# Decoder layer: selective state-space scan, windowed attention, top-two expert feed-forward

A Trainium2 kernel in raw Bass, and a series of changes to it. Each change is traced through the code, then its result is given.

The kernel loads all weights except `w_dt` once and then handles the batch in groups of four sequences. Each group runs a normalisation, projections, a convolution and a state-space scan over channels of 128 rows, then windowed attention sequence by sequence, then a routed feed-forward. In the scan the scalar engine makes decays in four PSUM banks, the gpsimd and vector engines work in an eight-slot `ring`, and the tensor engine sums the slots, while the step sizes of the next channel are prepared inside the current one. Large intermediates overlay one `shared` buffer. Every order between engines comes from named semaphores, most with running targets, and some begin at a count set by `dve.sem_inc`.

## The inputs

The reference program's inputs, by name, type and shape:

~~~text
x: float32 [64, 128, 512]
ctx_2048: float32 [64, 128, 512]
L0_attn_in_proj_w: float32 [2048, 512]
L0_attn_conv_w: float32 [1024, 1, 4]
L0_attn_conv_b: float32 [1024]
L0_attn_x_proj_w: float32 [160, 1024]
L0_attn_dt_proj_w: float32 [1024, 128]
L0_attn_dt_proj_b: float32 [1024]
L0_attn_A_log: float32 [1024, 16]
L0_attn_D: float32 [1024]
L0_attn_out_proj_w: float32 [512, 1024]
L0_xattn_w_in: float32 [384, 128]
L0_xattn_b_in: float32 [384]
L0_xattn_w_out: float32 [128, 128]
L0_xattn_b_out: float32 [128]
L0_xattn_w_ct: float32 [128, 128]
L0_xattn_b_ct: float32 [128]
L0_ffn_router_w: float32 [8, 512]
L0_ffn_down_w: float32 [8, 16, 512]
L0_ffn_up_w: float32 [8, 512, 16]
~~~

## The kernel

This version passes the check below.

~~~python
import concourse.bass as bass
from concourse import mybir
from contextlib import ExitStack
def decoder_layer(nc, x_d, ctx_d, w_in_d, conv_w_d, conv_b_d, w_xt_d, w_xbc_d, w_dt_d, dt_b_d, a_log_d,
                  d_skip_d, w_outp_d, w_qk_d, b_qk_d, w_v_d, b_v_d, w_o_d, b_o_d, w_ct_d, b_ct_d,
                  w_router_d, w_down_d, w_up_d, ident_d, ident_bf_d, band_d, stack_d, den_d, iota_d, out_d):
    F32, BF, U32 = mybir.dt.float32, mybir.dt.bfloat16, mybir.dt.uint32
    ALU, ACT, AX = mybir.AluOpType, mybir.ActivationFunctionType, mybir.AxisListType
    P = 128
    B, T, H = x_d.shape
    GB = 4
    NG = B // GB
    NT = GB * T
    KH = H // P
    I = w_outp_d.shape[1] * P
    NI = I // P
    N = a_log_d.shape[2]
    KC = conv_w_d.shape[2]
    NHEAD, DH = 8, 16
    NJ = 2
    NE = w_router_d.shape[2]
    EPS = 1e-5
    NB4 = H // P
    WIN = 2 * P
    RING = 8
    DAR = 4
    POOL_C = (1, 4, 7, 10, 12)
    NPC = len(POOL_C)
    NDC = N - NPC
    LAG = 3
    stack = ExitStack()
    with stack:
        def sb(name, shape, dt=F32):
            return stack.enter_context(nc.sbuf_tensor(name, shape, dt))
        def sem(name):
            return stack.enter_context(nc.semaphore(name))
        w_in = sb("w_in", [P, KH, 2 * I])
        conv_w = sb("conv_w", [P, NI, KC])
        conv_b = sb("conv_b", [P, NI])
        w_xt = sb("w_xt", [P, NI, P])
        w_xbc = sb("w_xbc", [P, NI, 96])
        dt_b = sb("dt_b", [P, NI])
        a_neg = sb("a_neg", [P, NI, N])
        d_skip = sb("d_skip", [P, NI])
        w_outp = sb("w_outp", [P, NI, H])
        w_qk = sb("w_qk", [P, 4, P])
        b_qk = sb("b_qk", [P, 4])
        w_v = sb("w_v", [P, P])
        b_v = sb("b_v", [P, NJ])
        w_o = sb("w_o", [P, NJ, P])
        b_o = sb("b_o", [P, 1])
        w_ct = sb("w_ct", [P, P])
        b_ct = sb("b_ct", [P, 1])
        w_router = sb("w_router", [P, KH, NE])
        w_down = sb("w_down", [P, KH, P])
        w_up = sb("w_up", [P, H])
        ident = sb("ident", [P, P])
        ident_bf = sb("ident_bf", [P, P], BF)
        band = sb("band", [P, 2, WIN], BF)
        stack3 = sb("stack3", [96, 32], BF)
        den_sel = sb("den_sel", [P, P])
        iota = sb("iota", [P, NE])
        neg_half = sb("neg_half", [P, GB])
        held = sb("held", [P, 1])
        x = sb("x", [P, GB, H])
        u = sb("u", [P, NI, NT])
        gate = sb("gate", [P, NI, NT])
        ring = sb("ring", [P, RING, NT])
        delta = sb("delta", [P, 2, NT])
        du = sb("du", [P, 2, NT])
        soft = sb("soft", [P, NT])
        tmp = sb("tmp", [P, NT])
        y_tmp = sb("y_tmp", [P, NT])
        ts = sb("ts", [P, NT])
        w_dt = sb("w_dt", [P, 2, P])
        ln_st = sb("ln_st", [P, GB, 6])
        ln_mv = sb("ln_mv", [P, GB, 2])
        ln_rs = sb("ln_rs", [P, GB])
        shared = sb("shared", [P, 32 * NT])
        def part(at, *dims):
            size = 1
            for d in dims:
                size *= d
            v = shared[:, at:at + size]
            if len(dims) == 1:
                return v
            names = "abcd"[:len(dims)]
            return v.rearrange("p (" + " ".join(names) + ") -> p " + " ".join(names),
                               **dict(zip(names, dims)))
        bc = part(0, 2 * N, NT)
        xn = part(0, GB, H)
        xt = part(2048, KH, NT)
        hc0 = part(4096, 2, NT)
        probs = part(0, NB4, 2, 4, WIN)
        qk = part(8192, 4, H)
        o_sb = part(10240, NJ, H)
        rden = part(11264, NJ, H)
        relu_o = part(12288, H)
        xb = part(12800, H)
        enc = part(13312, H)
        v_aug = part(13824, NB4, NHEAD, 32)
        nmax = part(14848, NB4, NJ, P)
        act_e = part(4096, NT)
        gated = part(4608, NT)
        g_rep = part(5120, GB, NE, 16)
        small = part(6000, 16 * 32)
        bc_hi = ring[0:96, 0, 0:NT // 2].bitcast(BF)
        bc_mid = ring[0:96, 1, 0:NT // 2].bitcast(BF)
        bc_r1 = ring[0:96, 2, :]
        bc_r2 = ring[0:96, 3, :]
        bc_st = ring[0:96, 4, 0:NT // 2].bitcast(BF)
        ps = stack.enter_context(nc.psum_tensor("ps", [P, 8, 512], F32))
        w_loaded = sem("w_loaded")
        x_in, x_out, enc_in = sem("x_in"), sem("x_out"), sem("enc_in")
        dtw_in = [sem("dtw_in_even"), sem("dtw_in_odd")]
        const_done, setup_done, a_exp = sem("const_done"), sem("setup_done"), sem("a_exp")
        bo_ps, bo_done = sem("bo_ps"), sem("bo_done")
        ln_stat, ln_aggr, ln_eps, ln_rstd, ln_out = (sem("ln_stat"), sem("ln_aggr"), sem("ln_eps"),
                                                     sem("ln_rstd"), sem("ln_out"))
        xt_ps, xt_done = sem("xt_ps"), sem("xt_done")
        hin_ps, gin_ps, tap3_done, tap_done, conv_done, u_done, gate_done = (
            sem("hin_ps"), sem("gin_ps"), sem("tap3_done"), sem("tap_done"), sem("conv_done"),
            sem("u_done"), sem("gate_done"))
        ts_ps, ts_done, bc_ps, split_done = sem("ts_ps"), sem("ts_done"), sem("bc_ps"), sem("split_done")
        rep_ps, rep_a, rep_v = sem("rep_ps"), sem("rep_a"), sem("rep_v")
        da_zeroed = sem("da_zeroed")
        dt_ps, sp_abs, sp_exp, sp_ln, sp_r, sp_c, sp_d, relu_dt, dt_done, du_done = (
            sem("dt_ps"), sem("sp_abs"), sem("sp_exp"), sem("sp_ln"), sem("sp_r"), sem("sp_c"),
            sem("sp_d"), sem("relu_dt"), sem("dt_done"), sem("du_done"))
        da_done, dbx_done, h_done, hcd_done, hcp_done, hc_used = (
            sem("da_done"), sem("dbx_done"), sem("h_done"), sem("hcd_done"), sem("hcp_done"), sem("hc_used"))
        y_sum, y_done, outp_ps, x1_done = sem("y_sum"), sem("y_done"), sem("outp_ps"), sem("x1_done")
        att_zero = sem("att_zero")
        xb_done, qk_ps, qk_done, v_ps, v_done = (sem("xb_done"), sem("qk_ps"), sem("qk_done"),
                                                 sem("v_ps"), sem("v_done"))
        s_ps, max_done, shift_ps, q_done = sem("s_ps"), sem("max_done"), sem("shift_ps"), sem("q_done")
        st_ps, p_done, o_ps, o_done = sem("st_ps"), sem("p_done"), sem("o_ps"), sem("o_done")
        den_ps, rden_done, on_done, wo_ps = sem("den_ps"), sem("rden_done"), sem("on_done"), sem("wo_ps")
        relu_done, enc_used, ct_ps, x2_done = (sem("relu_done"), sem("enc_used"), sem("ct_ps"),
                                               sem("x2_done"))
        down_ps, act_done, logit_ps, small_done, lexp_done, grep_done, gt_ps, gated_done = (
            sem("down_ps"), sem("act_done"), sem("logit_ps"), sem("small_done"), sem("lexp_done"),
            sem("grep_done"), sem("gt_ps"), sem("gated_done"))
        gate_step, up_ps, x3_done = sem("gate_step"), sem("up_ps"), sem("x3_done")
        H0 = DAR
        U0 = RING
        NSMALL = 13
        resident = [(w_in, w_in_d), (conv_w, conv_w_d), (conv_b, conv_b_d), (w_xt, w_xt_d),
                    (w_xbc, w_xbc_d), (dt_b, dt_b_d), (a_neg, a_log_d), (d_skip, d_skip_d),
                    (w_outp, w_outp_d), (w_qk, w_qk_d), (b_qk, b_qk_d), (w_v, w_v_d), (b_v, b_v_d),
                    (w_o, w_o_d), (b_o, b_o_d), (w_ct, w_ct_d), (b_ct, b_ct_d), (w_router, w_router_d),
                    (w_down, w_down_d), (w_up, w_up_d), (ident, ident_d), (ident_bf, ident_bf_d),
                    (band, band_d), (stack3, stack_d), (den_sel, den_d), (iota, iota_d)]
        ALL_W = 16 * len(resident)
        def window(blk):
            lo = 64 if blk == 0 else 0
            hi = WIN - 64 if blk == NB4 - 1 else WIN
            return lo, hi, blk * P - 64 + lo
        block = stack.enter_context(nc.Block())
        @block.sync
        def _(sp):
            for dst, src in resident:
                sp.dma_start(dst[:], src).then_inc(w_loaded, 16)
            with sp.Fori(0, NG) as g:
                sp.wait_ge(x_out, g * 16)
                sp.dma_start(x[:], x_d[bass.ds(g * GB, GB)].rearrange("b t h -> t b h")).then_inc(x_in, 16)
                with sp.Fori(0, NI // 2) as m:
                    for p in range(2):
                        c = g * NI + m * 2 + p
                        sp.wait_ge(dt_ps, c)
                        sp.dma_start(w_dt[:, p, :], w_dt_d[:, bass.ds((m * 2 + p) * P, P)]).then_inc(dtw_in[p], 16)
                with sp.Fori(0, GB) as b:
                    sp.wait_ge(enc_used, g * GB + b)
                    sp.wait_ge(x1_done, (g + 1) * GB)
                    sp.dma_start(enc, ctx_d[g * GB + b]).then_inc(enc_in, 16)
                sp.wait_ge(x3_done, (g + 1) * GB)
                sp.dma_start(out_d[bass.ds(g * GB, GB)].rearrange("b t h -> t b h"), x[:]).then_inc(x_out, 16)
            sp.wait_ge(x_out, NG * 16)
        @block.gpsimd
        def _(pool):
            nc.gpsimd.memset(neg_half[:], -0.5).then_inc(const_done, 1)
            pool.wait_ge(const_done, 1)
            def rstd(use, g):
                pool.wait_ge(ln_eps, g * 3 + use + 1)
                nc.gpsimd.tensor_tensor(ln_rs[:], ln_rs[:], neg_half[:], ALU.pow).then_inc(ln_rstd, 1)
            def times_c(k, p, n, slot):
                pool.wait_ge(h_done, H0 + 1 + k)
                nc.gpsimd.tensor_tensor(ring[:, slot, :], ring[:, slot, :], bc[:, N + n, :],
                                        ALU.mult).then_inc(hcp_done, 1)
            with pool.Fori(0, NG) as g:
                rstd(0, g)
                with pool.Fori(0, NI // 2) as m:
                    for p in range(2):
                        c = g * NI + m * 2 + p
                        if p == 0:
                            pool.wait_ge(rep_a, (g + 1) * 4)
                            pool.wait_ge(rep_v, (g + 1) * 4)
                        pool.wait_ge(du_done, c + 1)
                        for n in range(N):
                            pool.wait_ge(hc_used, c * N + n + 1)
                            nc.gpsimd.tensor_tensor(ring[:, n % RING, :], du[:, p, :], bc[:, n, :],
                                                    ALU.mult).then_inc(dbx_done, 1)
                            if n - LAG in POOL_C:
                                times_c(c * N + n - LAG, p, n - LAG, (n - LAG) % RING)
                rstd(1, g)
                nc.gpsimd.memset(v_aug[:, :, :, DH + 1:32], 0.0).then_inc(att_zero, 1)
                nc.gpsimd.memset(nmax, 0.0).then_inc(att_zero, 1)
                nc.gpsimd.memset(v_aug[:, :, :, DH:DH + 1], 1.0).then_inc(att_zero, 1)
                rstd(2, g)
        @block.scalar
        def _(act):
            act.wait_ge(w_loaded, ALL_W)
            nc.scalar.activation(a_neg[:], a_neg[:], ACT.Exp).then_inc(a_exp, 1)
            act.wait_ge(bo_ps, 1)
            nc.scalar.activation(b_o[:], ps[:, 0, 0:1], ACT.Identity, bias=b_o[:]).then_inc(bo_done, 1)
            act.wait_ge(bo_done, 1)
            act.wait_ge(setup_done, 2)
            def transposed(g, use):
                for k in range(KH):
                    act.wait_ge(xt_ps, g * 2 * KH + use * KH + k + 1)
                    nc.scalar.copy(xt[:, k, :], ps[:, k, :]).then_inc(xt_done, 1)
            def soft_parts(c, ic, p):
                act.wait_ge(dt_ps, c + 2)
                act.wait_ge(du_done, c)
                nc.scalar.activation(soft[:], ps[:, 6 + p, :], ACT.Abs, bias=dt_b[:, bass.ds(ic, 1)]).then_inc(sp_abs, 1)
                act.wait_ge(sp_abs, c + 1)
                nc.scalar.activation(soft[:], soft[:], ACT.Exp, scale=-1.0).then_inc(sp_exp, 1)
                act.wait_ge(sp_exp, c + 1)
                nc.scalar.activation(delta[:, p, :], soft[:], ACT.Ln, bias=1.0).then_inc(sp_ln, 1)
            def decays(c, ic, p, ahead):
                act.wait_ge(dt_done, c + 1)
                d_in = delta[:, p, :].rearrange("p (b t) -> p b t", b=GB)[:, :, 1:T]
                for n in range(N):
                    act.wait_ge(h_done, c * N + n + 1)
                    nc.scalar.activation(
                        ps[:, n % DAR, :].rearrange("p (b t) -> p b t", b=GB)[:, :, 1:T], d_in, ACT.Exp,
                        scale=a_neg[:, bass.ds(ic, 1), n]).then_inc(da_done, 1)
                    if n == 4 and ahead:
                        soft_parts(c + 1, ic + 1, 1 - p)
            def exps(blk, pair, st, i):
                lo, hi, _ = window(blk)
                bank = 2 * (st % 3)
                act.wait_ge(st_ps, i * 8 + st + 1)
                nc.scalar.activation(
                    probs[:, blk, :, 2 * pair:2 * pair + 2, lo:hi].rearrange("p j a w -> p a j w"),
                    ps[:, bank:bank + 2, :].rearrange("p a (j w) -> p a j w", j=NJ)[:, :, :, lo:hi],
                    ACT.Exp).then_inc(p_done, 1)
            with act.Fori(0, NG) as g:
                transposed(g, 0)
                for ic in range(NI):
                    if ic >= 2:
                        act.wait_ge(u_done, g * NI + ic - 1)
                    act.wait_ge(hin_ps, g * NI + ic + 1)
                    nc.scalar.activation(hc0[:, ic % 2, :], ps[:, 4 + ic % 2, :], ACT.Identity,
                                         scale=conv_w[:, ic, KC - 1:KC], bias=conv_b[:, ic:ic + 1]).then_inc(tap3_done, 1)
                    act.wait_ge(gin_ps, g * NI + ic + 1)
                    nc.scalar.activation(gate[:, ic, :], ps[:, 6 + ic % 2, :], ACT.Silu).then_inc(gate_done, 1)
                    if ic:
                        act.wait_ge(conv_done, g * NI + ic)
                        nc.scalar.activation(u[:, ic - 1, :], hc0[:, (ic - 1) % 2, :], ACT.Silu).then_inc(u_done, 1)
                act.wait_ge(conv_done, (g + 1) * NI)
                nc.scalar.activation(u[:, NI - 1, :], hc0[:, (NI - 1) % 2, :], ACT.Silu).then_inc(u_done, 1)
                act.wait_ge(ts_ps, g + 1)
                nc.scalar.copy(ts[:], ps[:, 0, :]).then_inc(ts_done, 1)
                for q in range(0, 8, 2):
                    act.wait_ge(rep_ps, g * 8 + q + 1)
                    nc.scalar.copy(bc[:, 4 * q:4 * q + 4, :], ps[:, 0:4, :]).then_inc(rep_a, 1)
                soft_parts(g * NI, 0, 0)
                act.wait_ge(da_zeroed, g + 1)
                with act.Fori(0, NI // 2 - 1) as m:
                    decays(g * NI + m * 2, m * 2, 0, True)
                    decays(g * NI + m * 2 + 1, m * 2 + 1, 1, True)
                decays(g * NI + NI - 2, NI - 2, 0, True)
                decays(g * NI + NI - 1, NI - 1, 1, False)
                with act.Fori(0, GB) as b:
                    i = g * GB + b
                    for j in range(4):
                        act.wait_ge(qk_ps, i * 4 + j + 1)
                        nc.scalar.activation(qk[:, j, :], ps[:, j, :], ACT.Identity, scale=0.25 if j < 2 else 1.0,
                                             bias=b_qk[:, j:j + 1]).then_inc(qk_done, 1)
                    for st in range(8):
                        exps(st // 2, st % 2, st, i)
                    for j in range(NJ):
                        act.wait_ge(o_ps, i + 1)
                        nc.scalar.copy(o_sb[:, j, :], ps[:, 6 + j, :]).then_inc(o_done, 1)
                    act.wait_ge(wo_ps, i + 1)
                    nc.scalar.activation(relu_o, ps[:, 2, :], ACT.Relu, bias=b_o[:]).then_inc(relu_done, 1)
                transposed(g, 1)
                act.wait_ge(down_ps, g + 1)
                nc.scalar.activation(act_e, ps[:, 4, :], ACT.Silu).then_inc(act_done, 1)
                act.wait_ge(small_done, g * NSMALL + 6)
                nc.scalar.activation(small[:, 64:96], small[:, 64:96], ACT.Exp).then_inc(lexp_done, 1)
        @block.tensor
        def _(pe):
            pe.wait_ge(w_loaded, ALL_W)
            nc.tensor.matmul(ps[:, 0, 0:1], w_o[:, 0, :], b_v[:, 0:1], start=True, stop=False)
            nc.tensor.matmul(ps[:, 0, 0:1], w_o[:, 1, :], b_v[:, 1:2], start=False, stop=True).then_inc(bo_ps, 1)
            pe.wait_ge(bo_done, 1)
            def transposes(g, use):
                pe.wait_ge(ln_out, g * 2 * GB + use * GB + GB)
                for k in range(KH):
                    for b in range(GB):
                        last = nc.tensor.transpose(ps[:, k, b * T:(b + 1) * T], xn[:, b, k * P:(k + 1) * P], ident[:])
                    last.then_inc(xt_ps, 1)
            def dt_product(c, pr, p):
                pe.wait_ge(dtw_in[p], (pr + 1) * 16)
                pe.wait_ge(relu_dt, c)
                nc.tensor.matmul(ps[:, 6 + p, :], w_dt[:, p, :], ts[:], start=True, stop=True).then_inc(dt_ps, 1)
            def sums(c, pr, p, ahead):
                for n in range(N):
                    if n in POOL_C:
                        pe.wait_ge(hcp_done, c * NPC + POOL_C.index(n) + 1)
                    else:
                        pe.wait_ge(hcd_done, c * NDC + len([a for a in range(n) if a not in POOL_C]) + 1)
                    nc.tensor.matmul(ps[:, 4 + p, :], ident[:], ring[:, n % RING, :],
                                     start=(n == 0), stop=(n == N - 1)).then_inc(hc_used, 1)
                    if n == 0 and ahead:
                        dt_product(c + 1, pr + p, 1 - p)
            with pe.Fori(0, NG) as g:
                transposes(g, 0)
                for ic in range(NI):
                    for half, bank, made in ((0, 4, hin_ps), (1, 6, gin_ps)):
                        if ic >= 2:
                            pe.wait_ge((conv_done, gate_done)[half], g * NI + ic - 1)
                        for k in range(KH):
                            if ic == 0:
                                pe.wait_ge(xt_done, g * 2 * KH + k + 1)
                            col = half * I + ic * P
                            last = nc.tensor.matmul(ps[:, bank + ic % 2, :], w_in[:, k, col:col + P], xt[:, k, :],
                                                    start=(k == 0), stop=(k == KH - 1))
                        last.then_inc(made, 1)
                for ic in range(NI):
                    pe.wait_ge(u_done, g * NI + ic + 1)
                    t_last = nc.tensor.matmul(ps[:, 0, :], w_xt[:, ic, :], u[:, ic, :],
                                              start=(ic == 0), stop=(ic == NI - 1))
                    b_last = nc.tensor.matmul(ps[0:96, 1, :], w_xbc[:, ic, :], u[:, ic, :],
                                              start=(ic == 0), stop=(ic == NI - 1))
                t_last.then_inc(ts_ps, 1)
                b_last.then_inc(bc_ps, 1)
                pe.wait_ge(split_done, g * 6 + 6)
                pe.wait_ge(ts_done, g + 1)
                for q in range(8):
                    if q >= 2:
                        pe.wait_ge((rep_a, rep_v)[q % 2], g * 4 + q // 2)
                    for r in range(4):
                        s = 4 * q + r
                        last = nc.tensor.matmul(ps[:, 4 * (q % 2) + r, :], stack3[:, s:s + 1].to_broadcast([96, P]),
                                                bc_st, start=True, stop=True)
                    last.then_inc(rep_ps, 1)
                pe.wait_ge(rep_v, g * 4 + 4)
                dt_product(g * NI, g * (NI // 2), 0)
                with pe.Fori(0, NI // 2 - 1) as m:
                    sums(g * NI + m * 2, g * (NI // 2) + m, 0, True)
                    sums(g * NI + m * 2 + 1, g * (NI // 2) + m, 1, True)
                sums(g * NI + NI - 2, g * (NI // 2) + NI // 2 - 1, 0, True)
                sums(g * NI + NI - 1, g * (NI // 2) + NI // 2 - 1, 1, False)
                pe.wait_ge(y_done, (g + 1) * NI)
                for b in range(GB):
                    for ic in range(NI):
                        last = nc.tensor.matmul(ps[:, b, :], gate[:, ic, b * T:(b + 1) * T], w_outp[:, ic, :],
                                                start=(ic == 0), stop=(ic == NI - 1))
                    last.then_inc(outp_ps, 1)
                with pe.Fori(0, GB) as b:
                    i = g * GB + b
                    pe.wait_ge(att_zero, (g + 1) * 3)
                    pe.wait_ge(xb_done, i + 1)
                    for j in range(4):
                        nc.tensor.matmul(ps[:, j, :], w_qk[:, j, :], xb, start=True, stop=True).then_inc(qk_ps, 1)
                    for kb in range(NB4):
                        last = nc.tensor.matmul(ps[:, 4, kb * P:(kb + 1) * P], xb[:, kb * P:(kb + 1) * P], w_v[:],
                                                start=True, stop=True)
                    last.then_inc(v_ps, 1)
                    pe.wait_ge(qk_done, i * 4 + 4)
                    for st in range(8):
                        blk, pair = st // 2, st % 2
                        lo, hi, at = window(blk)
                        bank = 2 * (st % 3)
                        if st == 2:
                            pe.wait_ge(v_done, i + 1)
                        if st >= 3:
                            pe.wait_ge(max_done, i * 8 + st - 2)
                        for a in range(2):
                            out = ps[:, bank + a, :].rearrange("p (j w) -> p j w", j=NJ)
                            nc.tensor.matmul(out[:, :, lo:hi], ident_bf[:],
                                             band[:, 0:1, lo:hi].to_broadcast([P, NJ, hi - lo]),
                                             start=True, stop=False, skip_group_check=True)
                        for j in range(NJ):
                            for a in range(2):
                                r = 32 * (2 * pair + a)
                                last = nc.tensor.matmul(
                                    ps[:, bank + a, j * WIN + lo:j * WIN + hi],
                                    qk[r:r + DH, j, blk * P:(blk + 1) * P], qk[r:r + DH, 2 + j, at:at + hi - lo],
                                    start=False, stop=True, skip_group_check=True)
                        last.then_inc(s_ps, 1)
                    pe.wait_ge(max_done, i * 8 + 8)
                    for j in range(NJ):
                        for qb in range(NB4):
                            last = nc.tensor.matmul(ps[:, 6 + j, qb * P:(qb + 1) * P], nmax[:, qb, j, :], ident[:],
                                                    start=True, stop=True)
                        last.then_inc(shift_ps, 1)
                    pe.wait_ge(q_done, i * 2 + 2)
                    for st in range(8 + 2):
                        if st < 8:
                            blk, pair = st // 2, st % 2
                            lo, hi, at = window(blk)
                            bank = 2 * (st % 3)
                            if st >= 3:
                                pe.wait_ge(p_done, i * 8 + st - 2)
                            for a in range(2):
                                out = ps[:, bank + a, :].rearrange("p (j w) -> p j w", j=NJ)
                                nc.tensor.matmul(out[:, :, lo:hi], ident_bf[:],
                                                 band[:, 1:2, lo:hi].to_broadcast([P, NJ, hi - lo]),
                                                 start=True, stop=False, skip_group_check=True)
                            for j in range(NJ):
                                for a in range(2):
                                    r = 32 * (2 * pair + a)
                                    last = nc.tensor.matmul(
                                        ps[:, bank + a, j * WIN + lo:j * WIN + hi],
                                        qk[r:r + 32, 2 + j, blk * P:(blk + 1) * P], qk[r:r + 32, j, at:at + hi - lo],
                                        start=False, stop=True, skip_group_check=True)
                            last.then_inc(st_ps, 1)
                        if st >= 2 and st % 2 == 1:
                            kb = (st - 3) // 2
                            lo, hi, at = window(kb)
                            pe.wait_ge(p_done, i * 8 + 2 * kb + 2)
                            for j in range(NJ):
                                for hp in range(4):
                                    last = nc.tensor.matmul(
                                        ps[32 * hp:32 * hp + 32, 6 + j, at:at + hi - lo],
                                        v_aug[:, kb, 4 * j + hp, :], probs[:, kb, j, hp, lo:hi],
                                        start=(kb == 0), stop=(kb == NB4 - 1), skip_group_check=True)
                    last.then_inc(o_ps, 1)
                    for j in range(NJ):
                        pe.wait_ge(o_done, i * 2 + j + 1)
                        nc.tensor.matmul(ps[:, j, :], den_sel[:], o_sb[:, j, :], start=True, stop=True).then_inc(den_ps, 1)
                    for j in range(NJ):
                        pe.wait_ge(on_done, i * 2 + j + 1)
                        last = nc.tensor.matmul(ps[:, 2, :], w_o[:, j, :], o_sb[:, j, :], start=(j == 0), stop=(j == 1))
                    last.then_inc(wo_ps, 1)
                    pe.wait_ge(enc_used, i + 1)
                    nc.tensor.matmul(ps[:, 3, :], w_ct[:], relu_o, start=True, stop=True).then_inc(ct_ps, 1)
                transposes(g, 1)
                for k in range(KH):
                    pe.wait_ge(xt_done, g * 2 * KH + KH + k + 1)
                    last = nc.tensor.matmul(ps[:, 4, :], w_down[:, k, :], xt[:, k, :], start=(k == 0), stop=(k == KH - 1))
                last.then_inc(down_ps, 1)
                for b in range(GB):
                    for k in range(KH):
                        last = nc.tensor.matmul(ps[:, 5, b * NE:(b + 1) * NE], xt[:, k, b * T:(b + 1) * T],
                                                w_router[:, k, :], start=(k == 0), stop=(k == KH - 1))
                last.then_inc(logit_ps, 1)
                pe.wait_ge(grep_done, g + 1)
                for b in range(GB):
                    last = nc.tensor.matmul(ps[:, 6, b * T:(b + 1) * T], g_rep[:, b].rearrange("p e i -> p (e i)"),
                                            ident[:], start=True, stop=True)
                last.then_inc(gt_ps, 1)
                pe.wait_ge(gated_done, g + 1)
                for b in range(GB):
                    nc.tensor.matmul(ps[:, b, :], gated[:, b * T:(b + 1) * T], w_up[:], start=True, stop=True).then_inc(up_ps, 1)
        @block.vector
        def _(dve):
            dve.wait_ge(a_exp, 1)
            dve.wait_ge(const_done, 1)
            nc.vector.tensor_scalar(a_neg[:], a_neg[:], -1.0, None, ALU.mult).then_inc(setup_done, 1)
            dve.sem_inc(h_done, H0)
            dve.sem_inc(hc_used, U0)
            dve.sem_inc(dt_ps, 1)
            dve.sem_inc(relu_dt, 1)
            nc.vector.tensor_scalar(b_qk[:, 0:NJ], b_qk[:, 0:NJ], 0.25, None, ALU.mult).then_inc(setup_done, 1)
            def hold():
                nc.vector.tensor_copy(held[:], neg_half[:, 0:1])
            def norm_stats(g, use):
                n = g * 3 + use
                for b in range(GB):
                    nc.vector.bn_stats(ln_st[:, b, :], x[:, b, :]).then_inc(ln_stat, 1)
                dve.wait_ge(ln_stat, (n + 1) * GB)
                hold()
                for b in range(GB):
                    nc.vector.bn_aggr(ln_mv[:, b, :], ln_st[:, b, :]).then_inc(ln_aggr, 1)
                dve.wait_ge(ln_aggr, (n + 1) * GB)
                nc.vector.tensor_scalar(ln_rs[:], ln_mv[:, :, 1], EPS, None, ALU.add).then_inc(ln_eps, 1)
                dve.wait_ge(ln_rstd, n + 1)
            def norm_all(g, use):
                norm_stats(g, use)
                for b in range(GB):
                    nc.vector.tensor_scalar(xn[:, b, :], x[:, b, :], ln_mv[:, b, 0:1], ln_rs[:, b:b + 1],
                                            ALU.subtract, ALU.mult).then_inc(ln_out, 1)
            def soft_step(s, c, ic, p):
                if s == 0:
                    dve.wait_ge(sp_exp, c + 1)
                    dve.wait_ge(dt_done, c)
                    nc.vector.tensor_scalar(tmp[:], soft[:], 1.0, 1.0, ALU.add, ALU.subtract).then_inc(sp_r, 1)
                elif s == 1:
                    dve.wait_ge(sp_r, c + 1)
                    nc.vector.tensor_tensor(tmp[:], soft[:], tmp[:], ALU.subtract).then_inc(sp_c, 1)
                elif s == 2:
                    dve.wait_ge(sp_c, c + 1)
                    dve.wait_ge(sp_ln, c + 1)
                    nc.vector.tensor_tensor(delta[:, p, :], delta[:, p, :], tmp[:], ALU.add).then_inc(sp_d, 1)
                elif s == 3:
                    dve.wait_ge(sp_d, c + 1)
                    nc.vector.tensor_scalar(tmp[:], ps[:, 6 + p, :], dt_b[:, bass.ds(ic, 1)], 0.0, ALU.add,
                                            ALU.max).then_inc(relu_dt, 1)
                elif s == 4:
                    dve.wait_ge(relu_dt, c + 2)
                    nc.vector.tensor_tensor(delta[:, p, :], delta[:, p, :], tmp[:], ALU.add).then_inc(dt_done, 1)
                elif s == 5:
                    dve.wait_ge(dt_done, c + 1)
                    nc.vector.tensor_tensor(du[:, p, :], delta[:, p, :], u[:, bass.ds(ic, 1), :], ALU.mult).then_inc(du_done, 1)
            def times_c(c, n):
                dve.wait_ge(h_done, H0 + 1 + c * N + n)
                nc.vector.tensor_tensor(ring[:, n % RING, :], ring[:, n % RING, :], bc[:, N + n, :],
                                        ALU.mult).then_inc(hcd_done, 1)
            def scans(c, ic, p, ahead):
                for n in range(N):
                    dve.wait_ge(da_done, c * N + n + 1)
                    dve.wait_ge(dbx_done, c * N + n + 1)
                    nc.vector.tensor_tensor_scan(ring[:, n % RING, :], ps[:, n % DAR, :], ring[:, n % RING, :], 0.0,
                                                 ALU.mult, ALU.add).then_inc(h_done, 1)
                    if n and n - 1 not in POOL_C:
                        times_c(c, n - 1)
                    if ahead and 7 <= n < 13:
                        soft_step(n - 7, c + 1, ic + 1, 1 - p)
                times_c(c, N - 1)
                dve.wait_ge(hc_used, U0 + (c + 1) * N)
                dve.wait_ge(y_done, c)
                nc.vector.scalar_tensor_tensor(y_tmp[:], u[:, bass.ds(ic, 1), :], d_skip[:, bass.ds(ic, 1)], ps[:, 4 + p, :],
                                               ALU.mult, ALU.add).then_inc(y_sum, 1)
                dve.wait_ge(y_sum, c + 1)
                nc.vector.tensor_tensor(gate[:, bass.ds(ic, 1), :], y_tmp[:], gate[:, bass.ds(ic, 1), :], ALU.mult).then_inc(y_done, 1)
            def chain(i, k):
                dve.wait_ge(small_done, i * NSMALL + k)
            with dve.Fori(0, NG) as g:
                dve.wait_ge(x_in, (g + 1) * 16)
                norm_all(g, 0)
                for ic in range(NI):
                    acc = hc0[:, ic % 2, :].rearrange("p (b t) -> p b t", b=GB)
                    src = ps[:, 4 + ic % 2, :].rearrange("p (b t) -> p b t", b=GB)
                    dve.wait_ge(tap3_done, g * NI + ic + 1)
                    for s in range(1, KC):
                        if s > 1:
                            dve.wait_ge(tap_done, (g * NI + ic) * 2 + s - 1)
                        nc.vector.scalar_tensor_tensor(acc[:, :, s:T], src[:, :, 0:T - s],
                                                       conv_w[:, ic, KC - 1 - s:KC - s], acc[:, :, s:T],
                                                       ALU.mult, ALU.add).then_inc(tap_done if s < KC - 1 else conv_done, 1)
                dve.wait_ge(bc_ps, g + 1)
                nc.vector.tensor_copy(bc_hi, ps[0:96, 1, :]).then_inc(split_done, 1)
                dve.wait_ge(split_done, g * 6 + 1)
                nc.vector.tensor_tensor(bc_r1, ps[0:96, 1, :], bc_hi, ALU.subtract).then_inc(split_done, 1)
                dve.wait_ge(split_done, g * 6 + 2)
                nc.vector.tensor_copy(bc_mid, bc_r1).then_inc(split_done, 1)
                nc.vector.tensor_copy(bc_st[0:32], bc_hi[0:32])
                dve.wait_ge(split_done, g * 6 + 3)
                nc.vector.tensor_tensor(bc_r2, bc_r1, bc_mid, ALU.subtract).then_inc(split_done, 1)
                nc.vector.tensor_copy(bc_st[32:64], bc_mid[32:64]).then_inc(split_done, 1)
                dve.wait_ge(split_done, g * 6 + 5)
                nc.vector.tensor_copy(bc_st[64:96], bc_r2[64:96]).then_inc(split_done, 1)
                for q in range(1, 8, 2):
                    dve.wait_ge(rep_ps, g * 8 + q + 1)
                    nc.vector.tensor_copy(bc[:, 4 * q:4 * q + 4, :], ps[:, 4:8, :]).then_inc(rep_v, 1)
                dve.wait_ge(rep_a, g * 4 + 4)
                nc.vector.memset(ps[:, 0:DAR, :].rearrange("p s (b t) -> p s b t", b=GB)[:, :, :, 0:1], 0.0).then_inc(da_zeroed, 1)
                for s in range(6):
                    soft_step(s, g * NI, 0, 0)
                with dve.Fori(0, NI // 2 - 1) as m:
                    scans(g * NI + m * 2, m * 2, 0, True)
                    scans(g * NI + m * 2 + 1, m * 2 + 1, 1, True)
                scans(g * NI + NI - 2, NI - 2, 0, True)
                scans(g * NI + NI - 1, NI - 1, 1, False)
                for b in range(GB):
                    dve.wait_ge(outp_ps, g * GB + b + 1)
                    nc.vector.tensor_tensor(x[:, b, :], ps[:, b, :], x[:, b, :], ALU.add).then_inc(x1_done, 1)
                dve.wait_ge(x1_done, (g + 1) * GB)
                norm_stats(g, 1)
                hold()
                with dve.Fori(0, GB) as b:
                    i = g * GB + b
                    nc.vector.tensor_scalar(xb, x[:, bass.ds(b, 1), :], ln_mv[:, bass.ds(b, 1), 0], ln_rs[:, bass.ds(b, 1)],
                                            ALU.subtract, ALU.mult).then_inc(xb_done, 1)
                    dve.wait_ge(att_zero, (g + 1) * 3)
                    dve.wait_ge(v_ps, i + 1)
                    nc.vector.tensor_copy(v_aug[:, :, :, 0:DH].rearrange("p k h d -> p (k h) d"),
                                          ps[:, 4, :].rearrange("p (a d) -> p a d", d=DH)).then_inc(v_done, 1)
                    for st in range(8):
                        blk, pair = st // 2, st % 2
                        lo, hi, _ = window(blk)
                        bank = 2 * (st % 3)
                        dve.wait_ge(s_ps, i * 8 + st + 1)
                        dst = nmax[:, blk].rearrange("p j (a r) -> p a j r", r=32)[:, 2 * pair:2 * pair + 2, :, DH]
                        nc.vector.tensor_reduce(
                            dst, ps[:, bank:bank + 2, :].rearrange("p a (j w) -> p a j w", j=NJ)[:, :, :, lo:hi],
                            AX.X, ALU.max, negate=True).then_inc(max_done, 1)
                    for j in range(NJ):
                        dve.wait_ge(shift_ps, i * 2 + j + 1)
                        nc.vector.tensor_tensor(qk[:, j, :], ps[:, 6 + j, :], qk[:, j, :], ALU.add).then_inc(q_done, 1)
                    for j in range(NJ):
                        dve.wait_ge(den_ps, i * 2 + j + 1)
                        nc.vector.reciprocal(rden[:, j, :], ps[:, j, :]).then_inc(rden_done, 1)
                    for j in range(NJ):
                        dve.wait_ge(rden_done, i * 2 + j + 1)
                        nc.vector.tensor_tensor(o_sb[:, j, :], o_sb[:, j, :], rden[:, j, :], ALU.mult).then_inc(on_done, 1)
                    dve.wait_ge(enc_in, (i + 1) * 16)
                    dve.wait_ge(relu_done, i + 1)
                    nc.vector.tensor_tensor(relu_o, relu_o, enc, ALU.mult).then_inc(enc_used, 1)
                    dve.wait_ge(ct_ps, i + 1)
                    nc.vector.scalar_tensor_tensor(x[:, bass.ds(b, 1), :], ps[:, 3, :], b_ct[:], x[:, bass.ds(b, 1), :],
                                                   ALU.add, ALU.add).then_inc(x2_done, 1)
                dve.wait_ge(x2_done, (g + 1) * GB)
                norm_all(g, 2)
                lg = small[:, 0:32].rearrange("p (b e) -> p b e", b=GB)
                top = small[:, 32:64].rearrange("p (b e) -> p b e", b=GB)
                ex = small[:, 64:96].rearrange("p (b e) -> p b e", b=GB)
                tot, rtot = small[:, 96:100], small[:, 100:104]
                idx = small[:, 128:160].bitcast(U32).rearrange("p (b e) -> p b e", b=GB)
                idf = small[:, 160:168].rearrange("p (b s) -> p b s", b=GB)
                eq = small[:, 192:256].rearrange("p (b s e) -> p b s e", b=GB, s=2)
                wt = small[:, 256:288].rearrange("p (b e) -> p b e", b=GB)
                dve.wait_ge(logit_ps, g + 1)
                nc.vector.tensor_copy(lg, ps[:, 5, 0:GB * NE].rearrange("p (b e) -> p b e", b=GB)).then_inc(small_done, 1)
                chain(g, 1)
                hold()
                for b in range(GB):
                    nc.vector.max(top[:, b, :], lg[:, b, :]).then_inc(small_done, 1)
                chain(g, 5)
                nc.vector.tensor_tensor(ex, lg, top[:, :, 0:1].to_broadcast([P, GB, NE]), ALU.subtract).then_inc(small_done, 1)
                dve.wait_ge(lexp_done, g + 1)
                nc.vector.tensor_reduce(tot, ex, AX.X, ALU.add).then_inc(small_done, 1)
                chain(g, 7)
                nc.vector.reciprocal(rtot, tot).then_inc(small_done, 1)
                chain(g, 8)
                nc.vector.tensor_tensor(wt, ex, rtot.rearrange("p (b o) -> p b o", o=1).to_broadcast([P, GB, NE]),
                                        ALU.mult).then_inc(small_done, 1)
                chain(g, 9)
                hold()
                for b in range(GB):
                    nc.vector.max(top[:, b, :], wt[:, b, :])
                nc.vector.tensor_copy(lg, wt).then_inc(small_done, 1)
                chain(g, 10)
                hold()
                for b in range(GB):
                    nc.vector.max_index(idx[:, b, :], top[:, b, :], wt[:, b, :])
                nc.vector.tensor_copy(lg, wt).then_inc(small_done, 1)
                chain(g, 11)
                nc.vector.tensor_copy(idf, idx[:, :, 0:2]).then_inc(small_done, 1)
                chain(g, 12)
                for s in range(2):
                    last = nc.vector.tensor_tensor(
                        eq[:, :, s, :], iota[:].rearrange("p (o e) -> p o e", o=1).to_broadcast([P, GB, NE]),
                        idf[:, :, s:s + 1].to_broadcast([P, GB, NE]), ALU.is_equal)
                last.then_inc(small_done, 1)
                chain(g, 13)
                nc.vector.tensor_tensor(eq[:, :, 0, :], eq[:, :, 0, :], eq[:, :, 1, :], ALU.add).then_inc(gate_step, 1)
                dve.wait_ge(gate_step, g * 2 + 1)
                nc.vector.tensor_tensor(wt, wt, eq[:, :, 0, :], ALU.mult).then_inc(gate_step, 1)
                dve.wait_ge(gate_step, g * 2 + 2)
                nc.vector.tensor_copy(g_rep, small[:, 256:288].rearrange("p (b e o) -> p b e o", b=GB, o=1)
                                      .to_broadcast([P, GB, NE, 16])).then_inc(grep_done, 1)
                dve.wait_ge(gt_ps, g + 1)
                dve.wait_ge(act_done, g + 1)
                nc.vector.tensor_tensor(gated, ps[:, 6, :], act_e, ALU.mult).then_inc(gated_done, 1)
                for b in range(GB):
                    dve.wait_ge(up_ps, g * GB + b + 1)
                    nc.vector.tensor_tensor(x[:, b, :], ps[:, b, :], x[:, b, :], ALU.add).then_inc(x3_done, 1)
def kernel(**inputs):
    import numpy as np
    import ml_dtypes
    import concourse.bacc as bacc
    from concourse.bass_utils import run_bass_kernel_spmd
    a = {k: np.asarray(v) for k, v in inputs.items()}
    P, DH, NHEAD, NJ = 128, 16, 8, 2
    def chunks(w):
        return np.ascontiguousarray(np.swapaxes(w.reshape(-1, P, *w.shape[1:]), 0, 1))
    def pad_heads(w, axis_first):
        out = np.zeros((NJ, 4, 32) + w.shape[1:], np.float32)
        out[:, :, :DH] = w.reshape((NJ, 4, DH) + w.shape[1:])
        return out.reshape((NJ, P) + w.shape[1:])
    w_in, b_in = a["L0_xattn_w_in"], a["L0_xattn_b_in"]
    xp = a["L0_attn_x_proj_w"].T
    w_qk = np.concatenate([pad_heads(w_in[0:P], 0), pad_heads(w_in[P:2 * P], 0)])
    b_qk = np.concatenate([pad_heads(b_in[0:P], 0), pad_heads(b_in[P:2 * P], 0)]).T.copy()
    b_qk.reshape(4, 32, 4)[:, DH, 2:4] = 1.0
    row, col = np.arange(P)[:, None], np.arange(2 * P)[None, :]
    outside = np.abs(col - 64 - row) > 64
    band = np.zeros((P, 2, 2 * P), np.float32)
    band[:, 0][outside] = -1e37
    band[:, 1][outside] = -1e37
    den = np.zeros((P, P), np.float32)
    for hp in range(4):
        den[32 * hp + DH, 32 * hp:32 * hp + 32] = 1.0
    bf = ml_dtypes.bfloat16
    f = np.ascontiguousarray
    feeds = {
        "x": a["x"], "ctx": a["ctx_2048"],
        "w_in": chunks(a["L0_attn_in_proj_w"].T),
        "conv_w": chunks(a["L0_attn_conv_w"][:, 0, :]), "conv_b": chunks(a["L0_attn_conv_b"]),
        "w_xt": chunks(xp[:, 0:P]), "w_xbc": chunks(np.tile(xp[:, P:], (1, 3))),
        "w_dt": f(a["L0_attn_dt_proj_w"].T), "dt_b": chunks(a["L0_attn_dt_proj_b"]),
        "a_log": chunks(a["L0_attn_A_log"]), "d_skip": chunks(a["L0_attn_D"]),
        "w_outp": chunks(a["L0_attn_out_proj_w"].T),
        "w_qk": f(w_qk.transpose(2, 0, 1)), "b_qk": f(b_qk),
        "w_v": f(w_in[2 * P:].T), "b_v": f(pad_heads(b_in[2 * P:], 0).T),
        "w_o": f(pad_heads(a["L0_xattn_w_out"].T, 0).transpose(1, 0, 2)), "b_o": a["L0_xattn_b_out"].reshape(P, 1),
        "w_ct": a["L0_xattn_w_ct"], "b_ct": a["L0_xattn_b_ct"].reshape(P, 1),
        "w_router": chunks(a["L0_ffn_router_w"].T),
        "w_down": chunks(a["L0_ffn_down_w"].reshape(P, -1).T),
        "w_up": f(a["L0_ffn_up_w"].transpose(0, 2, 1).reshape(P, -1)),
        "ident": np.eye(P, dtype=np.float32), "ident_bf": np.eye(P).astype(bf), "band": band.astype(bf),
        "stack": np.tile(np.eye(32), (3, 1)).astype(bf), "den": den,
        "iota": np.tile(np.arange(8, dtype=np.float32), (P, 1)),
    }
    nc = bacc.Bacc("TRN2", target_bir_lowering=False, num_devices=1)
    aps = [nc.dram_tensor(f"in_{k}", v.shape, mybir.dt.from_np(v.dtype), kind="ExternalInput").ap()
           for k, v in feeds.items()]
    out = nc.dram_tensor("out", a["x"].shape, mybir.dt.float32, kind="ExternalOutput").ap()
    decoder_layer(nc, *aps, out)
    r = run_bass_kernel_spmd(nc, [{f"in_{k}": v for k, v in feeds.items()}], core_ids=[0])
    return r.results[0]["out"]
~~~

## The check

Each version is built for the chip and then run in the instruction-level simulator with its race detector on. The run must end, and the outputs must be finite and agree with the reference within bounds. A version can fail by a data race (a PSUM bank conflict among them), a semaphore race, a deadlock, NaN or inf, wrong values, a read of memory that it has not written, or a refusal by the build. The simulator fills memory that was never written with NaN and refuses most reads of bytes that still belong to an earlier tile.

## Change 1, to the kernel above

~~~diff
--- before.py
+++ after.py
@@ -111,8 +111,7 @@
         bc_st = ring[0:96, 4, 0:NT // 2].bitcast(BF)
         ps = stack.enter_context(nc.psum_tensor("ps", [P, 8, 512], F32))
         w_loaded = sem("w_loaded")
-        x_in, x_out, enc_in = sem("x_in"), sem("x_out"), sem("enc_in")
-        dtw_in = [sem("dtw_in_even"), sem("dtw_in_odd")]
+        x_in, x_out, dtw_in, enc_in = sem("x_in"), sem("x_out"), sem("dtw_in"), sem("enc_in")
         const_done, setup_done, a_exp = sem("const_done"), sem("setup_done"), sem("a_exp")
         bo_ps, bo_done = sem("bo_ps"), sem("bo_done")
         ln_stat, ln_aggr, ln_eps, ln_rstd, ln_out = (sem("ln_stat"), sem("ln_aggr"), sem("ln_eps"),
@@ -168,7 +167,7 @@
                     for p in range(2):
                         c = g * NI + m * 2 + p
                         sp.wait_ge(dt_ps, c)
-                        sp.dma_start(w_dt[:, p, :], w_dt_d[:, bass.ds((m * 2 + p) * P, P)]).then_inc(dtw_in[p], 16)
+                        sp.dma_start(w_dt[:, p, :], w_dt_d[:, bass.ds((m * 2 + p) * P, P)]).then_inc(dtw_in, 16)
                 with sp.Fori(0, GB) as b:
                     sp.wait_ge(enc_used, g * GB + b)
                     sp.wait_ge(x1_done, (g + 1) * GB)
@@ -297,16 +296,16 @@
             nc.tensor.matmul(ps[:, 0, 0:1], w_o[:, 1, :], b_v[:, 1:2], start=False, stop=True).then_inc(bo_ps, 1)
             pe.wait_ge(bo_done, 1)
             def transposes(g, use):
-                pe.wait_ge(ln_out, g * 2 * GB + use * GB + GB)
+                pe.wait_ge(ln_out, g * 3 * GB + use * GB + GB)
                 for k in range(KH):
                     for b in range(GB):
                         last = nc.tensor.transpose(ps[:, k, b * T:(b + 1) * T], xn[:, b, k * P:(k + 1) * P], ident[:])
                     last.then_inc(xt_ps, 1)
-            def dt_product(c, pr, p):
-                pe.wait_ge(dtw_in[p], (pr + 1) * 16)
+            def dt_product(c, p):
+                pe.wait_ge(dtw_in, (c + 1) * 16)
                 pe.wait_ge(relu_dt, c)
                 nc.tensor.matmul(ps[:, 6 + p, :], w_dt[:, p, :], ts[:], start=True, stop=True).then_inc(dt_ps, 1)
-            def sums(c, pr, p, ahead):
+            def sums(c, p, ahead):
                 for n in range(N):
                     if n in POOL_C:
                         pe.wait_ge(hcp_done, c * NPC + POOL_C.index(n) + 1)
@@ -315,7 +314,7 @@
                     nc.tensor.matmul(ps[:, 4 + p, :], ident[:], ring[:, n % RING, :],
                                      start=(n == 0), stop=(n == N - 1)).then_inc(hc_used, 1)
                     if n == 0 and ahead:
-                        dt_product(c + 1, pr + p, 1 - p)
+                        dt_product(c + 1, 1 - p)
             with pe.Fori(0, NG) as g:
                 transposes(g, 0)
                 for ic in range(NI):
@@ -348,12 +347,12 @@
                                                 bc_st, start=True, stop=True)
                     last.then_inc(rep_ps, 1)
                 pe.wait_ge(rep_v, g * 4 + 4)
-                dt_product(g * NI, g * (NI // 2), 0)
+                dt_product(g * NI, 0)
                 with pe.Fori(0, NI // 2 - 1) as m:
-                    sums(g * NI + m * 2, g * (NI // 2) + m, 0, True)
-                    sums(g * NI + m * 2 + 1, g * (NI // 2) + m, 1, True)
-                sums(g * NI + NI - 2, g * (NI // 2) + NI // 2 - 1, 0, True)
-                sums(g * NI + NI - 1, g * (NI // 2) + NI // 2 - 1, 1, False)
+                    sums(g * NI + m * 2, 0, True)
+                    sums(g * NI + m * 2 + 1, 1, True)
+                sums(g * NI + NI - 2, 0, True)
+                sums(g * NI + NI - 1, 1, False)
                 pe.wait_ge(y_done, (g + 1) * NI)
                 for b in range(GB):
                     for ic in range(NI):
~~~

The two semaphores of the `w_dt` loads are merged into one `dtw_in`, counted by channel, and the `ln_out` target in `transposes` now advances by `3 * GB` per group. Two things are to be checked: whether `dtw_in` at `(c + 1) * 16` proves that the `w_dt` slice read by `dt_product` has fully landed, and whether `ln_out` reaches the target of `transposes` in every group.

`sp.wait_ge(dt_ps, c)` gates each load, and `dt_ps` starts at 1 through `dve.sem_inc(dt_ps, 1)`. The loads for `c` = 0 and `c` = 1 ask for 0 and 1, so neither waits for a product, and both end in `.then_inc(dtw_in, 16)`. The Trainium skill's DMA page states that the DMA engines finish independently and each post their share of the 16. Eight engines that have finished both loads give 16 counts while the other eight still owe load 0. In group 0 `dt_product(g * NI, 0)` waits for exactly 16, so the wait can pass before `w_dt[:, 0, :]` has fully landed. Either load can meet it, which is a semaphore race.

`ln_out` is raised only by `norm_all`, called twice a group with `GB` = 4 counts each, so 8 per group. Group 0 asks for 4 and 8, and both are met. At `g` = 1 and `use` = 0 the target is 16 where 12 stand, a second fault that would block the tensor engine. The first `dtw_in` wait lies in group 0 and is met first.

Verdict: it fails with a semaphore race.

Result: the version failed with a semaphore race.

~~~text
SemaphoreRace: PE (I-1330) waits for semaphore $103 dtw_in >= 16, which can be met by SP (I-109) (incremented it to 16) and also by SP (I-119) (incremented it to 32): on hardware the wait may pass after either.
~~~

## Change 2, to the kernel above

~~~diff
--- before.py
+++ after.py
@@ -297,7 +297,7 @@
             nc.tensor.matmul(ps[:, 0, 0:1], w_o[:, 1, :], b_v[:, 1:2], start=False, stop=True).then_inc(bo_ps, 1)
             pe.wait_ge(bo_done, 1)
             def transposes(g, use):
-                pe.wait_ge(ln_out, g * 2 * GB + use * GB + GB)
+                pe.wait_ge(ln_out, g * 3 * GB + use * GB + GB)
                 for k in range(KH):
                     for b in range(GB):
                         last = nc.tensor.transpose(ps[:, k, b * T:(b + 1) * T], xn[:, b, k * P:(k + 1) * P], ident[:])
~~~

The wait on `ln_out` in `transposes` now advances by `3 * GB` per group where it advanced by `2 * GB`. Two things are to be checked: whether the `norm_all` calls raise `ln_out` to the new target in every group, and whether for both values of `use` that target means that all `GB` blocks of `xn` for that call have been written.

`norm_all` runs twice a group, as `norm_all(g, 0)` and `norm_all(g, 2)`, and each call raises `ln_out` by `GB` = 4. `norm_stats(g, 1)` on its own raises none, so a group adds 8. Group 0 asks for 4 and 8, and both are reached. At `g` = 1 and `use` = 0 the target is 12 + 0 + 4 = 16, but `norm_all(1, 0)` brings the count only to 12. The missing 4 can come only from `norm_all(1, 2)`.

Each count is attached to the `tensor_scalar` that writes one block of `xn`. In group 0 the targets 4 and 8 therefore mean all four blocks of the respective call. In group 1 the call's four blocks are complete at 12, so 16 asks for the second call's blocks as well.

The circle closes there. The tensor engine waits for `ln_out` and raises no `xt_ps`, so the scalar engine stays in `transposed(1, 0)`. Without `xt_done` there is no `hin_ps`, hence no `tap3_done`. The vector engine waits for `tap3_done` and never reaches `norm_all(1, 2)`.

Verdict: it deadlocks.

Result: the version deadlocked.

~~~text
DeadlockException: Deadlock detected!
simulate(): machine quiescent with 39 timeline(s) still parked — deadlock:
  core 0 I-1116: parked on DeviceAcquire { device: Engine { engine: PE, component: WAIT_STAGE }, role: OTHER, parts: DeviceParts { mask: 65535, mode: 0 } }
  core 0 I-1116: parked on SemWait { wait: SyncWait { sync_type: semaphore, id: 115, ant_name: Some("ln_out"), wait_mode: sem_ge_reg, wait_value: None, wait_reg: Some("PE_tmp_1113") }, receive_overhead_ns: 29 }
  core 0 I-1117: parked on DeviceAcquire { device: Engine { engine: PE, component: WAIT_STAGE }, role: OTHER, parts: DeviceParts { mask: 65535, mode: 0 } }
  core 0 I-1118: parked on DeviceAcquire { device: Engine { engine: PE, component: WAIT_STAGE }, role: OTHER, parts: DeviceParts { mask: 65535, mode: 0 } }
[cut]
~~~

## Change 3, to the kernel above

~~~diff
--- before.py
+++ after.py
@@ -167,10 +167,10 @@
                 with sp.Fori(0, NI // 2) as m:
                     for p in range(2):
                         c = g * NI + m * 2 + p
-                        sp.wait_ge(dt_ps, c)
+                        sp.wait_ge(dt_ps, c + 1)
                         sp.dma_start(w_dt[:, p, :], w_dt_d[:, bass.ds((m * 2 + p) * P, P)]).then_inc(dtw_in[p], 16)
                 with sp.Fori(0, GB) as b:
-                    sp.wait_ge(enc_used, g * GB + b)
+                    sp.wait_ge(enc_used, g * GB + b + 1)
                     sp.wait_ge(x1_done, (g + 1) * GB)
                     sp.dma_start(enc, ctx_d[g * GB + b]).then_inc(enc_in, 16)
                 sp.wait_ge(x3_done, (g + 1) * GB)
@@ -220,15 +220,15 @@
                     act.wait_ge(xt_ps, g * 2 * KH + use * KH + k + 1)
                     nc.scalar.copy(xt[:, k, :], ps[:, k, :]).then_inc(xt_done, 1)
             def soft_parts(c, ic, p):
-                act.wait_ge(dt_ps, c + 2)
-                act.wait_ge(du_done, c)
+                act.wait_ge(dt_ps, c + 3)
+                act.wait_ge(du_done, c + 1)
                 nc.scalar.activation(soft[:], ps[:, 6 + p, :], ACT.Abs, bias=dt_b[:, bass.ds(ic, 1)]).then_inc(sp_abs, 1)
                 act.wait_ge(sp_abs, c + 1)
                 nc.scalar.activation(soft[:], soft[:], ACT.Exp, scale=-1.0).then_inc(sp_exp, 1)
                 act.wait_ge(sp_exp, c + 1)
                 nc.scalar.activation(delta[:, p, :], soft[:], ACT.Ln, bias=1.0).then_inc(sp_ln, 1)
             def decays(c, ic, p, ahead):
-                act.wait_ge(dt_done, c + 1)
+                act.wait_ge(dt_done, c + 2)
                 d_in = delta[:, p, :].rearrange("p (b t) -> p b t", b=GB)[:, :, 1:T]
                 for n in range(N):
                     act.wait_ge(h_done, c * N + n + 1)
@@ -304,7 +304,7 @@
                     last.then_inc(xt_ps, 1)
             def dt_product(c, pr, p):
                 pe.wait_ge(dtw_in[p], (pr + 1) * 16)
-                pe.wait_ge(relu_dt, c)
+                pe.wait_ge(relu_dt, c + 1)
                 nc.tensor.matmul(ps[:, 6 + p, :], w_dt[:, p, :], ts[:], start=True, stop=True).then_inc(dt_ps, 1)
             def sums(c, pr, p, ahead):
                 for n in range(N):
@@ -502,10 +502,10 @@
                     nc.vector.tensor_scalar(tmp[:], ps[:, 6 + p, :], dt_b[:, bass.ds(ic, 1)], 0.0, ALU.add,
                                             ALU.max).then_inc(relu_dt, 1)
                 elif s == 4:
-                    dve.wait_ge(relu_dt, c + 2)
+                    dve.wait_ge(relu_dt, c + 3)
                     nc.vector.tensor_tensor(delta[:, p, :], delta[:, p, :], tmp[:], ALU.add).then_inc(dt_done, 1)
                 elif s == 5:
-                    dve.wait_ge(dt_done, c + 1)
+                    dve.wait_ge(dt_done, c + 2)
                     nc.vector.tensor_tensor(du[:, p, :], delta[:, p, :], u[:, bass.ds(ic, 1), :], ALU.mult).then_inc(du_done, 1)
             def times_c(c, n):
                 dve.wait_ge(h_done, H0 + 1 + c * N + n)
@@ -523,7 +523,7 @@
                         soft_step(n - 7, c + 1, ic + 1, 1 - p)
                 times_c(c, N - 1)
                 dve.wait_ge(hc_used, U0 + (c + 1) * N)
-                dve.wait_ge(y_done, c)
+                dve.wait_ge(y_done, c + 1)
                 nc.vector.scalar_tensor_tensor(y_tmp[:], u[:, bass.ds(ic, 1), :], d_skip[:, bass.ds(ic, 1)], ps[:, 4 + p, :],
                                                ALU.mult, ALU.add).then_inc(y_sum, 1)
                 dve.wait_ge(y_sum, c + 1)
~~~

Waits on `dt_ps`, `enc_used`, `du_done`, `dt_done`, `relu_dt` and `y_done` each ask for one more count, and the starting increments stay as they were. Two things are to be checked: whether `soft_parts` can get `dt_ps` at `c + 3` and `du_done` at `c + 1` on the first channel, and whether `enc_used` can reach `g * GB + b + 1` before the `enc` load it gates.

`dt_ps` and `relu_dt` both start at 1. The load for `c` = 0 asks for `dt_ps` at 1, the first `dt_product` asks for `relu_dt` at 1, and that product brings `dt_ps` to 2. `soft_parts(g * NI, 0, 0)` asks for 3. The next count is product 1, which stands in `sums` behind the matmul of `n` = 0, and that matmul waits for `hcd_done` at 1. Its first count is `times_c` in `scans`, behind six `soft_step` calls, the first of which waits for `sp_exp` at 1. `sp_exp` is raised in `soft_parts`, behind its `dt_ps` wait. The scalar engine waits for the tensor engine, that for the vector engine, and that for the scalar engine. The `du_done` wait at 1 stands next and is circular too, since its first count is `soft_step` 5.

`enc_used` must be 1 before the first `enc` load, yet its first count is the multiply that waits for `enc_in` at 16, raised only by that load. The sync engine does not get that far: it is held in the `w_dt` loop, asking for `dt_ps` at 3.

Verdict: it deadlocks.

Result: the version deadlocked.

~~~text
DeadlockException: Deadlock detected!
simulate(): machine quiescent with 9 timeline(s) still parked — deadlock:
  Core 0: ACT waits for PE, PE waits for DVE, DVE waits for ACT.
  The program has branches, so an instruction said to be still to come may never run.
  Core 0: ACT is stuck at I-484 (EventSemaphore, just before kernel.py:225): dt_ps (Sem133) is 2 and must be >= 3. PE I-1333 (Matmult, kernel.py:308) adds 1 on each pass of its loop, and PE is stuck in that loop at I-1348; 3 more instructions would add to it.
  Core 0: PE is stuck at I-1348 (Matmult, kernel.py:315): hcd_done (Sem146) is 0 and must be >= 1. DVE I-2184 (TensorTensor, kernel.py:512) would add 1, but comes 17 instructions after I-2147, where DVE is stuck; 43 more instructions would add to it.
[cut]
~~~

## Change 4, to the kernel above

~~~diff
--- before.py
+++ after.py
@@ -488,7 +488,6 @@
             def soft_step(s, c, ic, p):
                 if s == 0:
                     dve.wait_ge(sp_exp, c + 1)
-                    dve.wait_ge(dt_done, c)
                     nc.vector.tensor_scalar(tmp[:], soft[:], 1.0, 1.0, ALU.add, ALU.subtract).then_inc(sp_r, 1)
                 elif s == 1:
                     dve.wait_ge(sp_r, c + 1)
@@ -519,15 +518,14 @@
                                                  ALU.mult, ALU.add).then_inc(h_done, 1)
                     if n and n - 1 not in POOL_C:
                         times_c(c, n - 1)
-                    if ahead and 7 <= n < 13:
-                        soft_step(n - 7, c + 1, ic + 1, 1 - p)
+                    if ahead and 5 <= n < 11:
+                        soft_step(n - 5, c + 1, ic + 1, 1 - p)
                 times_c(c, N - 1)
                 dve.wait_ge(hc_used, U0 + (c + 1) * N)
-                dve.wait_ge(y_done, c)
-                nc.vector.scalar_tensor_tensor(y_tmp[:], u[:, bass.ds(ic, 1), :], d_skip[:, bass.ds(ic, 1)], ps[:, 4 + p, :],
+                nc.vector.scalar_tensor_tensor(tmp[:], u[:, bass.ds(ic, 1), :], d_skip[:, bass.ds(ic, 1)], ps[:, 4 + p, :],
                                                ALU.mult, ALU.add).then_inc(y_sum, 1)
                 dve.wait_ge(y_sum, c + 1)
-                nc.vector.tensor_tensor(gate[:, bass.ds(ic, 1), :], y_tmp[:], gate[:, bass.ds(ic, 1), :], ALU.mult).then_inc(y_done, 1)
+                nc.vector.tensor_tensor(gate[:, bass.ds(ic, 1), :], tmp[:], gate[:, bass.ds(ic, 1), :], ALU.mult).then_inc(y_done, 1)
             def chain(i, k):
                 dve.wait_ge(small_done, i * NSMALL + k)
             with dve.Fori(0, NG) as g:
@@ -572,7 +570,6 @@
                     nc.vector.tensor_tensor(x[:, b, :], ps[:, b, :], x[:, b, :], ALU.add).then_inc(x1_done, 1)
                 dve.wait_ge(x1_done, (g + 1) * GB)
                 norm_stats(g, 1)
-                hold()
                 with dve.Fori(0, GB) as b:
                     i = g * GB + b
                     nc.vector.tensor_scalar(xb, x[:, bass.ds(b, 1), :], ln_mv[:, bass.ds(b, 1), 0], ln_rs[:, bass.ds(b, 1)],
~~~

The vector engine runs `soft_step` two scans earlier, uses `tmp` in place of `y_tmp`, and drops a `dt_done` wait, a `y_done` wait and a `hold()`. Two things are to be checked: whether `sp_exp` can reach its target when `soft_step` first waits at `n == 5`, and whether each write of `tmp` is ordered after the last read of its earlier contents.

At `n == 5`, `soft_step(0, c + 1, ...)` waits for `sp_exp` at `c + 2`. Its `Exp` belongs to `soft_parts(c + 1, ...)`, issued after decay 4, which needs `h_done` at `c * N + 5`; with `H0` = 4 that is scan 0. `soft_parts` needs `dt_ps` at `c + 3`, the start of 1 plus products 0 to `c + 1`. Product `c + 1` follows the sum of `n` = 0, which needs `times_c(c, 0)`, issued at `n == 1`. All of it precedes `n == 5`.

Inside `soft_step`, waits on `sp_r`, `sp_c`, `sp_d` and `relu_dt` order `tmp`. Step 5 waits for `dt_done` at `c + 2`, so step 4 has read `tmp` before the `scalar_tensor_tensor` writes it; the dropped `dt_done` wait was covered by the same line. The gate multiply reads `tmp` last. Before the next write within a group, `times_c(c + 1, 0)` waits for a scan queued behind that multiply, and the Trainium skill's PSUM page states that VectorE's queue is strict FIFO. After a group's last channel, the `outp_ps` wait stands behind the tensor engine's `y_done` wait. The removed `hold()` writes only `held`; the operands of `xb` keep the `ln_aggr` and `ln_rstd` waits.

Verdict: it passes the check.

Result: the version passed the check.

## Change 5, to the kernel above

~~~diff
--- before.py
+++ after.py
@@ -572,12 +572,11 @@
                     nc.vector.tensor_tensor(x[:, b, :], ps[:, b, :], x[:, b, :], ALU.add).then_inc(x1_done, 1)
                 dve.wait_ge(x1_done, (g + 1) * GB)
                 norm_stats(g, 1)
-                hold()
+                dve.wait_ge(att_zero, (g + 1) * 2)
                 with dve.Fori(0, GB) as b:
                     i = g * GB + b
                     nc.vector.tensor_scalar(xb, x[:, bass.ds(b, 1), :], ln_mv[:, bass.ds(b, 1), 0], ln_rs[:, bass.ds(b, 1)],
                                             ALU.subtract, ALU.mult).then_inc(xb_done, 1)
-                    dve.wait_ge(att_zero, (g + 1) * 3)
                     dve.wait_ge(v_ps, i + 1)
                     nc.vector.tensor_copy(v_aug[:, :, :, 0:DH].rearrange("p k h d -> p (k h) d"),
                                           ps[:, 4, :].rearrange("p (a d) -> p a d", d=DH)).then_inc(v_done, 1)
@@ -618,7 +617,6 @@
                 dve.wait_ge(logit_ps, g + 1)
                 nc.vector.tensor_copy(lg, ps[:, 5, 0:GB * NE].rearrange("p (b e) -> p b e", b=GB)).then_inc(small_done, 1)
                 chain(g, 1)
-                hold()
                 for b in range(GB):
                     nc.vector.max(top[:, b, :], lg[:, b, :]).then_inc(small_done, 1)
                 chain(g, 5)
@@ -631,12 +629,10 @@
                 nc.vector.tensor_tensor(wt, ex, rtot.rearrange("p (b o) -> p b o", o=1).to_broadcast([P, GB, NE]),
                                         ALU.mult).then_inc(small_done, 1)
                 chain(g, 9)
-                hold()
                 for b in range(GB):
                     nc.vector.max(top[:, b, :], wt[:, b, :])
                 nc.vector.tensor_copy(lg, wt).then_inc(small_done, 1)
                 chain(g, 10)
-                hold()
                 for b in range(GB):
                     nc.vector.max_index(idx[:, b, :], top[:, b, :], wt[:, b, :])
                 nc.vector.tensor_copy(lg, wt).then_inc(small_done, 1)
~~~

The vector engine's `att_zero` wait moves ahead of the batch loop with target `(g + 1) * 2`, and four `hold()` calls are removed. Two things are to be checked: whether the memsets of `v_aug` and `nmax` are ordered before the vector engine writes those buffers in every group, and whether the `small_done` waits alone make `lg`, `wt` and `top` ready for `max` and `max_index`.

The gpsimd engine raises `att_zero` three times a group, while the moved wait asks for 2, 4 and 6 in groups 0, 1 and 2. Two finished groups already give 6, so from group 2 on this wait orders nothing. The tensor engine still has `pe.wait_ge(att_zero, (g + 1) * 3)` ahead of its `v_ps` and `s_ps` matmuls. The vector engine writes `v_aug` only after `dve.wait_ge(v_ps, i + 1)`, and `nmax` only after its `s_ps` wait. All three memsets of the group have ended before either write.

`lg` carries count 1 of `small_done` and `chain(g, 1)` precedes the first `max`; `wt` carries count 9 and `chain(g, 9)` precedes the second. That second set of `max` calls raises nothing, but `nc.vector.tensor_copy(lg, wt)` behind it carries count 10, for which `max_index` waits. The Trainium skill's VectorE page states that a semaphore, or one intervening vector operation, removes the stale read; the copy is such an operation and is itself waited for. `hold()` raises no semaphore, so the 13 counts of `NSMALL` are unchanged, and the operands of `xb` keep the `ln_aggr` and `ln_rstd` waits.

Verdict: it passes the check.

Result: the version passed the check.
